# A change to a kernel

A Trainium2 kernel in raw Bass. Each change is traced through the code before it is run; then its result is given, and at the end why.

## The inputs

From the reference program:

~~~python
kernel_name = 'mk_gnn_preln_d1_gnn_r32_a22cc9'
_drawn_inputs = setup_inputs
def setup_inputs(seed: int=0):
    np.random.seed(seed)
    _w = jnp.asarray
    def _rec_inputs():
        import jax
        import jax.numpy as jnp
        _gk = jax.random.key(seed)
        x = -0.000202 + 1 * jax.random.normal(jax.random.fold_in(_gk, 1), (50000, 128), jnp.float32)
        src = jax.random.randint(jax.random.fold_in(_gk, 2), (25000,), 0, 50000, jnp.int32)
        dst = jnp.minimum((50000 * jax.random.uniform(jax.random.fold_in(_gk, 3), (25000,)) ** 2.0).astype(jnp.int32), 49999)
        _o = jnp.argsort(dst, stable=True)
        src = src[_o]
        dst = dst[_o]
        edge_weight = jax.random.uniform(jax.random.fold_in(_gk, 12), (25000,), jnp.float32, 0.0, 0.999998)
        return (x, src, dst, edge_weight)
    x, src, dst, edge_weight = _rec_inputs()
    def _L0_gnn_setup():
        import jax, jax.numpy as jnp
        import numpy as np
        N, E, H = (50000, 25000, 128)
        LN_EPS = 1e-05
        def layer_norm(x, gamma, beta):
            mu = jnp.mean(x, axis=-1, keepdims=True)
            var = jnp.mean((x - mu) ** 2, axis=-1, keepdims=True)
            return (x - mu) * jax.lax.rsqrt(var + LN_EPS) * gamma + beta
        key = jax.random.key(seed)
        ks = jax.random.split(key, 8)
        sc = 1.0 / np.sqrt(2 * H)
        return {'x': jax.random.normal(ks[0], (N, H), dtype=jnp.float32), 'edge_index': jax.random.randint(ks[1], (2, E), 0, N, dtype=jnp.int64), 'edge_weights': jax.random.uniform(ks[2], (E,), dtype=jnp.float32), 'msg_w': jax.random.normal(ks[3], (2 * H, H), dtype=jnp.float32) * sc, 'msg_b': jnp.zeros((H,), jnp.float32), 'msg_g': jnp.ones((H,), jnp.float32), 'msg_beta': jnp.zeros((H,), jnp.float32), 'upd_w': jax.random.normal(ks[4], (2 * H, H), dtype=jnp.float32) * sc, 'upd_b': jnp.zeros((H,), jnp.float32), 'upd_g': jnp.ones((H,), jnp.float32), 'upd_beta': jnp.zeros((H,), jnp.float32), 'gate_w': jax.random.normal(ks[5], (H, 1), dtype=jnp.float32) / np.sqrt(H), 'gate_b': jnp.zeros((1,), jnp.float32)}
    _L0_gnn_all = _L0_gnn_setup()
    _L0_gnn_in = {k: v for k, v in _L0_gnn_all.items() if k in ('msg_w', 'msg_b', 'msg_g', 'msg_beta', 'upd_w', 'upd_b', 'upd_g', 'upd_beta', 'gate_w', 'gate_b')}
    del _L0_gnn_all
    return {'x': x, 'src': src, 'dst': dst, 'edge_weight': edge_weight, 'L0_gnn_msg_w': _L0_gnn_in['msg_w'], 'L0_gnn_msg_b': _L0_gnn_in['msg_b'], 'L0_gnn_msg_g': _L0_gnn_in['msg_g'], 'L0_gnn_msg_beta': _L0_gnn_in['msg_beta'], 'L0_gnn_upd_w': _L0_gnn_in['upd_w'], 'L0_gnn_upd_b': _L0_gnn_in['upd_b'], 'L0_gnn_upd_g': _L0_gnn_in['upd_g'], 'L0_gnn_upd_beta': _L0_gnn_in['upd_beta'], 'L0_gnn_gate_w': _L0_gnn_in['gate_w'], 'L0_gnn_gate_b': _L0_gnn_in['gate_b']}
def setup_inputs(seed=0):
    import zlib
    import numpy as np
    out = dict(_drawn_inputs(seed))
    spreads = {'L0_gnn_msg_b': (0.0, 0.659),
     'L0_gnn_msg_g': (1.0, 0.6),
     'L0_gnn_msg_beta': (0.0, 0.8),
     'L0_gnn_upd_b': (0.0, 0.1),
     'L0_gnn_upd_g': (1.0, 0.2),
     'L0_gnn_upd_beta': (0.0, 0.276)}
    factors = {}
    for name, (base, spread) in spreads.items():
        noise = np.random.default_rng([zlib.crc32(name.encode()), seed]).standard_normal(out[name].shape)
        drawn = base * np.exp(spread * noise) if base else spread * noise
        out[name] = jnp.asarray(drawn.astype(out[name].dtype))
    for name, factor in factors.items():
        out[name] = (out[name] * factor).astype(out[name].dtype)
    return out
~~~

## The kernel

This version passes the check below. Parts that the changes do not touch are left out, as marked.

~~~python
from contextlib import ExitStack
import concourse.bass as bass
from concourse import mybir
N, E, H = 50000, 25000, 128
P = 128
G = 4
NG = -(-N // (P * G))
LAST_BASE = N - P * G
J = 196
EG = J // G
EPAD = P * J
FULL = E // J
REST = E - FULL * J
WIDE = 112
RING = 32
EARLY = 5
AHEAD = 7
REFILLED = 36
STAGED = 14
DIRECT = EG - STAGED
EPS = 1e-5
FAR = float(1 << 20)
TINY = 1e-30
NO_NODE = 1 << 17
EUN = 8
XS = 8
BORDERS1, VIOLATIONS, FLAG, WEIGHTS, BORDERS2, TARGETS, MATRICES, MESSAGE_W, INDICES = 3, 7, 8, 15, 17, 18, 21, 27, 37
f32, bf16, i32 = mybir.dt.float32, mybir.dt.bfloat16, mybir.dt.int32
u32, u8 = mybir.dt.uint32, mybir.dt.uint8
ALU, ACT, AX = mybir.AluOpType, mybir.ActivationFunctionType, mybir.AxisListType
class Group:
    def __init__(self, at, turn=None, un=0, bases=None):
        self.at, self.turn, self.un, self.bases = at, turn, un, bases
    def back(self, k):
        return Group(self.at - k, self.turn, self.un, self.bases)
    def times(self, c, d=0):
        return c * self.at + d if self.turn is None else self.turn * (c * self.un) + (c * self.at + d)
    def rounds(self, c, d=0, ring=4):
        a = c * (self.at // ring) + d
        return a if self.turn is None else self.turn * (c * self.un // ring) + a
class Steps:
    def __init__(self, sem, per):
        self.sem, self.per, self.eng, self.g, self.n = sem, per, None, None, 0
    def begin(self, eng, g):
        self.eng, self.g, self.n = eng, g, 0
    def mark(self, ins):
        self.n += 1
        assert self.n <= self.per
        ins.then_inc(self.sem, 1)
    def wait(self):
        self.eng.wait_ge(self.sem, self.g.times(self.per, self.n))
    def after(self, eng, g, n=None):
        eng.wait_ge(self.sem, g.times(self.per, self.per if n is None else n))
def run_steps(eng, step, n_groups, skew, lead, un, first=0, beside=None, until=None):
    turns = ((n_groups - 1 if until is None else until) - lead) // un
    stop = lead + turns * un
    for s in range(first, lead):
        step(Group(s))
    with eng.Fori(0, turns) as i:
        bases = {}
        for u in range(un):
            step(Group(lead + u, i, un, bases))
    for s in range(stop, n_groups + skew):
        step(Group(s))
        if beside is not None and s >= n_groups:
            beside(Group(s - n_groups))
def straight_steps(step, n_groups, skew, first, beside=None):
    for s in range(first, n_groups + skew):
        step(Group(s))
        if beside is not None and s >= n_groups:
            beside(Group(s - n_groups))
def live(g, n_groups):
    return g.turn is not None or 0 <= g.at < n_groups
def beyond(g, n):
    return g.turn is not None or g.at >= n
def build(nc, x, src, dst, edge_weight, msg_w, msg_b, msg_g, msg_beta, upd_w, upd_b, upd_g, upd_beta,
          gate_w, gate_b, out):
    ctx = ExitStack()
    nc.disable_value_cache = True
    with ctx:
        def sb(name, shape, dt=f32):
            return ctx.enter_context(nc.sbuf_tensor(name, shape, dt))
        def sem(name):
            return ctx.enter_context(nc.semaphore(name))
        def sem4(name):
            return [sem(f"{name}{i}") for i in range(4)]
        sums_dram = nc.dram_tensor("running_sums", (EPAD, H), f32).ap()
        sorted_dram = nc.dram_tensor("sorted_edges", (EPAD, 4), i32).ap()
        staged_dram = nc.dram_tensor("staged_target_rows", (STAGED * P, G * H), f32).ap()
# ... lines 90 to 97 left out
        acc = sb("acc", [P, 4, G, H])
        at_ = sb("at", [P, 2, G * H])
# ... lines 100 to 104 left out
        be_msg = sb("be_msg", [P, H])
# ... lines 106 to 120 left out
        mv = sb("mv", [P, 4, 16, 2])
# ... lines 122 to 146 left out
        def pre(i, n=J):
            return prep[:, i * (J + 4):i * (J + 4) + n]
# ... lines 149 to 157 left out
        h_dst = xload
        TAIL_SLOT = EG - RING
# ... lines 160 to 168 left out
        pt = ctx.enter_context(nc.psum_tensor("pt", [P, 2, G * H], f32))
        pm = ctx.enter_context(nc.psum_tensor("pm", [P, G, H], f32))
        pa = ctx.enter_context(nc.psum_tensor("pa", [P, G * H], f32))
        py = ctx.enter_context(nc.psum_tensor("py", [P, 2, G, 2 * H], f32))
# ... lines 173 to 198 left out
        def stages(kind, names):
            return {n: Steps(sem(f"{kind}_{n}"), per) for n, per in names.items()}
# ... lines 201 to 218 left out
        ed = stages("edge", {**common, "stats": 4, "h": 2, "ht": 1, "flip": 2,
                             "gamma_m": 1,
                             "gate": 2,
                             "rest": 1,
                             "msgw": 1,
                             "sum": G,
# ... lines 225 to 228 left out
        def rows4(v):
            return v.rearrange("p (k h) -> p k h", h=H)
        def slot(g, part, n=G):
            a = (g.at % RING) * 2 * G * H + part * G * H
            return rows4(ring[:, a:a + n * H])
        def one_mark(L, eng, g, ins):
            L.begin(eng, g)
            L.mark(ins)
        def row_stats(L, g, rows, at):
            for m in range(rows.shape[1]):
                last = nc.vector.bn_stats(st[:, g.at % 4, at + m, :], rows[:, m, :])
            return last
        def aggregate(L, g, n):
            for m in range(n):
                last = nc.vector.bn_aggr(mv[:, (g.at + 1) % 4, m, :], st[:, g.at % 4, m, :])
            L.mark(last)
        def moment(L, g, n, which):
            s4 = (g.at + 1) % 4
            v = st[:, g.at % 4, 0:n, :]
            if which == 0:
                nc.vector.tensor_tensor(mv[:, s4, 0:n, 0], v[:, :, 1], v[:, :, 4], ALU.add)
                nc.vector.tensor_tensor(s_dif[:, 0:n], v[:, :, 1], v[:, :, 4], ALU.subtract)
                L.mark(nc.vector.tensor_tensor(s_var[:, 0:n], v[:, :, 2], v[:, :, 5], ALU.add))
            elif which == 1:
                L.mark(nc.vector.tensor_tensor(s_dif[:, 0:n], s_dif[:, 0:n], s_dif[:, 0:n], ALU.mult))
            else:
                L.mark(nc.vector.scalar_tensor_tensor(mv[:, s4, 0:n, 1], s_dif[:, 0:n], H / 4, s_var[:, 0:n],
                                                      ALU.mult, ALU.add))
        def logs(act, d, s, k, scale=1.0):
            one_mark(d["ln"], act, s, nc.scalar.activation(lnv[:, s.at % 4, 0:k], mv[:, s.at % 4, 0:k, 1], ACT.Ln,
                                                           bias=eps_col[:, :], scale=scale))
        def rstds(act, d, s, k):
            act.wait_ge(d["ln"].sem, s.times(1, 1))
            one_mark(d["rstd"], act, s, nc.scalar.activation(rs[:, s.at % 4, 0:k], lnv[:, s.at % 4, 0:k], ACT.Exp,
                                                             scale=-0.5))
        def minus_mean(dve, d, g, n, factor=-1.0):
            d["rstd"].after(dve, g.back(-1))
            s4 = (g.at + 1) % 4
            one_mark(d["nb"], dve, g, nc.vector.scalar_tensor_tensor(
                nb[:, s4, 0:n], mv[:, s4, 0:n, 0], factor, rs[:, s4, 0:n], ALU.mult, ALU.mult))
        def h_rows(g, dest, rows, at):
            s4 = (g.at + 1) % 4
            for m in range(rows.shape[1]):
                last = nc.scalar.activation(dest[:, m, :], rows[:, m, :], ACT.Relu, bias=nb[:, s4, at + m:at + m + 1],
                                            scale=rs[:, s4, at + m:at + m + 1])
            return last
        def squares(prod, slot, at, n=G, j=0, scale=float(H) ** -0.5):
            for k in range(n):
                last = nc.scalar.activation(junk[:, j, k, :], prod[:, k, 0:H], ACT.Square, scale=scale,
                                            accum_out=mv[:, slot, at + k, 1:2])
            return last
        def post(act, d, g, slot, at, n=G, scale=float(H) ** -0.5):
            d["upd"].after(act, g)
            squares(py[:, g.at % 2], slot, at, n, 0, scale)
            one_mark(d["post"], act, g, nc.scalar.activation(ge[:, g.at % 2, 0:n], py[:, g.at % 2, 0:n, H], ACT.Exp,
                                                             scale=-1.0))
        def gates(act, g, which):
            L, b = ed["gate"], g.at % 4
            if which == 0:
                ed["post"].after(act, g)
                L.begin(act, g)
                L.mark(nc.scalar.activation(e1[:, b, :], ge[:, g.at % 2, :], ACT.Ln, bias=1.0))
            else:
                L.wait()
                L.mark(nc.scalar.activation(gt[:, b, :], e1[:, b, :], ACT.Exp, scale=-1.0))
        def gated_relu(act, d, g, n=G, first=0, done=True):
            if first == 0:
                d["beta"].after(act, g)
            for k in range(first, n):
                last = nc.scalar.activation(t_buf[:, g.at % 4, k, :], t_buf[:, g.at % 4, k, :], ACT.Relu,
                                            scale=gt[:, g.at % 4, k:k + 1])
            if done:
                one_mark(d["relu"], act, g, last)
        def gain(dve, d, g, which, n=G):
            L, b = d["gain"], g.at % 4
            if which == 0:
                d["post"].after(dve, g)
                L.begin(dve, g)
                L.mark(nc.vector.tensor_scalar(e1[:, b, 0:n], ge[:, g.at % 2, 0:n], 1.0, None, ALU.add))
            elif which == 1:
                L.wait()
                L.mark(nc.vector.reciprocal(gt[:, b, 0:n], e1[:, b, 0:n]))
            else:
                L.wait()
                L.mark(nc.vector.tensor_scalar(omg[:, b, 0:n], gt[:, b, 0:n], -1.0, 1.0, ALU.mult, ALU.add))
        def mix_row(g, k, h, xr, dest):
            return nc.vector.scalar_tensor_tensor(dest[:, k, :], h[:, k, :], omg[:, g.at % 4, k:k + 1], xr[:, k, :],
                                                  ALU.mult, ALU.add)
        def over_rows(v, n=G):
            return v[:, :].unsqueeze(1).to_broadcast([P, n, H])
        def by_std(t, prod, slot, at, row, op=ALU.mult, n=G, before_last=None):
            for k in range(n):
                if k == n - 1 and before_last is not None:
                    before_last()
                last = nc.vector.scalar_tensor_tensor(t[:, k, :], prod[:, k, 0:H], rs[:, slot, at + k:at + k + 1],
                                                      row[:, :], ALU.mult, op)
            return last
        def beta(dve, d, g, t, by, n=G):
            d["gamma"].after(dve, g)
            one_mark(d["beta"], dve, g, nc.vector.tensor_tensor(t, t, over_rows(by, n), ALU.add))
        def final(eng, vec, d, g, dest, n=G):
            d["mix"].after(eng, g)
            d["relu"].after(eng, g)
            one_mark(d["final"], eng, g, vec.tensor_tensor(dest, dest, t_buf[:, g.at % 4, 0:n, :], ALU.add))
        block = ctx.enter_context(nc.Block(no_gpsimd_drain=True))
        @block.sync
        def _(sp):
            sp.wait_ge(s_memset, 1)
            def edge_column(dest, a, landed):
                for lo, hi in ((0, WIDE), (WIDE, FULL)):
                    sp.dma_start(dest[lo:hi, :], a[lo * J:hi * J].rearrange("(p j) -> p j", j=J)).then_inc(landed, 16)
                sp.dma_start(dest[FULL:FULL + 1, 0:REST], a[FULL * J:E].rearrange("(p j) -> p j", p=1)
                             ).then_inc(landed, 16)
            edge_column(dst_i, dst, s_dst)
            def base(g):
                return LAST_BASE if g.turn is None and g.at == NG - 1 else g.times(P * G)
            def rows(t, g):
                b = base(g)
                v = t[b:b + P * G, :] if g.turn is None else t[bass.ds(b, P * G), :]
                return v.rearrange("(p k) h -> p k h", k=G)
            def node_step(s):
# ... lines 350 to 360 left out
                if s.turn is not None and s.at in (lead + 1, lead + 5):
                    i = (s.at - lead) // 4
                    sp.wait_ge(s_bounced[i], s.turn * (G * 16) + G * 16)
                    sp.dma_start(staged_dram[bass.ds(s.turn * (2 * P) + i * P, P), :], bounce[i]).then_inc(s_staged[i], 16)
            lead = NG - 1 - 4 * STAGED
            node_step(Group(0))
# ... lines 367 to 374 left out
            def edge_step(g):
                ed["sum"].after(sp, g)
                c = g.times(G)
                v = sums_v[:, c:c + G, :] if g.turn is None else sums_v[:, bass.ds(c, G), :]
                sp.dma_start(v, acc[:, g.at % 4]).then_inc(s_sums[g.at % 4], 16)
                i = g.at - 3 - (DIRECT - RING)
                if g.turn is None and 0 <= i < STAGED:
                    q = i + DIRECT
                    ed["mix"].after(sp, Group(q - RING))
                    for b in range(2):
                        sp.wait_ge(s_staged[b], 16 * STAGED // 2)
                    if i >= 4:
                        sp.wait_ge(s_reload[i % 4], 16 * (i // 4))
                    sp.dma_start(slot(Group(q), 1), staged_dram[i * P:(i + 1) * P, :].rearrange("p (k h) -> p k h", k=G)
                                 ).then_inc(s_reload[i % 4], 16)
# ... lines 390 to 396 left out
        def _(pool):
# ... lines 398 to 406 left out
            nc.gpsimd.affine_select(out=above[:, :], in_=ones[:, :], compare_op=ALU.is_gt, fill=0.0, base=0,
                                    pattern=[[-1, P]], channel_multiplier=1).then_inc(s_const, 1)
            pool.wait_ge(s_prep, FLAG)
            unordered = pool.value_load(flag_i[0:1, 0:1], min_val=0, max_val=1)
            with pool.If(unordered > 0):
# ... lines 412 to 429 left out
            def gather(dest, rows, idx, s):
                pool.indirect_dma_start(out=dest, out_offset=None, in_=rows,
                                        in_offset=bass.IndirectOffsetOnAxis(ap=idx, axis=0),
                                        **(if_tail if rows is x else {})).then_inc(s, 16)
            def scatter(rows, idx, s):
                pool.indirect_dma_start(out=out, out_offset=bass.IndirectOffsetOnAxis(ap=idx, axis=0),
                                        in_=rows, in_offset=None, **if_tail).then_inc(s, 16)
            def gather_src(g, k):
                if k == 0 and g >= 4:
                    pool.wait_ge(s_gsrc[g % 4], G * 16 * (g // 4))
                c = g * G + k
                gather(slot(Group(g), 0)[:, k, :], x, src_i[:, c:c + 1], s_gsrc[g % 4])
            def gather_dst(g, k):
                if k == 0 and g >= 4:
                    pool.wait_ge(s_gdst[g % 4], G * 16 * (g // 4))
                c = g * G + k
                gather(slot(Group(g), 1)[:, k, :], x, gidx[:, c:c + 1], s_gdst[g % 4])
            pool.wait_ge(s_prep, BORDERS2)
            pool.wait_ge(s_e, 6 * 16)
            for g in range(EARLY):
                for k in range(G):
                    gather_src(g, k)
            pool.wait_ge(s_prep, TARGETS)
            prefetch = [(part, g, k) for g in range(RING)
                        for part in ((gather_dst,) if g < EARLY else (gather_src, gather_dst)) for k in range(G)]
# ... lines 455 to 476 left out
            for i in range(4):
                pool.wait_ge(s_st[i], 16 * len(range(i, NG, 4)))
            pool.wait_ge(s_prep, INDICES)
            refilled = 0
            for g in range(EG):
                if g == EG - 2:
                    for i in range(4):
                        pool.wait_ge(s_sums[i], 16 * len(range(i, EG, 4)))
                    gather(tail_f, sums_dram, tidx[:, 2:3], s_tf)
                pool.wait_ge(ed["final"].sem, g + 1)
                ed["flip"].after(pool, Group(min(g + 6, EG - 1)))
                for k in range(G):
                    c = g * G + k
                    scatter(o[:, g % 4, k, :], sidx[:, c:c + 1], s_scat[g % 4])
                upto = min(len(refills), (g + 1) * len(refills) // REFILLED + 1)
                for part, q, k in refills[refilled:upto]:
                    if k == 0 and part is gather_src:
# ... lines 494 to 505 left out
        def _(dve):
            prep_n = [0]
            def link(ins):
                prep_n[0] += 1
                ins.then_inc(s_prep, 1)
                dve.wait_ge(s_prep, prep_n[0])
# ... lines 512 to 519 left out
            def node_rows(s):
                g = s.back(4)
                fin, new = live(g, NG), live(s, NG)
                if fin:
                    gain(dve, nd, g, 0)
                if new:
                    dve.wait_ge(s_x[s.at % XS], s.rounds(16, 16, XS))
                    L = nd["stats"]
                    row_stats(L, s, xload[:, s.at % XS, 0:1], 0)
                if fin:
                    gain(dve, nd, g, 1)
                if new:
                    row_stats(L, s, xload[:, s.at % XS, 1:2], 1)
                if fin:
                    gain(dve, nd, g, 2)
                if live(s.back(1), NG):
                    minus_mean(dve, nd, s.back(1), G)
                if new:
                    L.begin(dve, s)
                    L.mark(row_stats(L, s, xload[:, s.at % XS, 2:4], 2))
                if fin:
                    if beyond(g, 4):
                        dve.wait_ge(s_st[g.at % 4], g.rounds(16))
                    nd["rstd"].after(dve, s)
                    one_mark(nd["gamma"], dve, g, by_std(t_buf[:, g.at % 4], py[:, g.at % 2], s.at % 4, G, g_upd, ALU.mult, G,
                                                         L.wait if new else None))
                elif new:
                    L.wait()
                if new:
                    aggregate(L, s, G)
                if fin:
                    nd["gain"].after(dve, g)
                    for k in range(G):
                        last = mix_row(g, k, hrow[:, g.at % 4], xload[:, g.at % XS], o[:, g.at % 4])
                    one_mark(nd["mix"], dve, g, last)
                    beta(dve, nd, g, t_buf[:, g.at % 4], be_upd)
            def node_sum(s):
                f = s.back(6)
                if live(f, NG):
                    final(dve, nc.vector, nd, f, o[:, f.at % 4])
            def node_step(s):
                node_rows(s)
                node_sum(s)
            def border_columns():
                link(nc.vector.tensor_copy(dst_f, dst_i[:, :]))
                nc.vector.tensor_scalar(dbf, ones[:, :], dst_f[:, 0:1], None, ALU.mult)
                link(nc.vector.tensor_scalar(dbl, ones[:, :], dst_f[:, J - 1:J], None, ALU.mult))
# ... lines 567 to 580 left out
            with dve.If(unordered > 0):
                fall = [0]
                def flink(ins, n=None):
                    fall[0] += 1
                    ins.then_inc(s_fall, 1)
                    dve.wait_ge(s_fall, fall[0] if n is None else n)
                nc.vector.memset(keys[:, E:EPAD], float(NO_NODE))
                nc.vector.memset(rec[:, :], 0)
# ... lines 589 to 671 left out
                                         ALU.subtract, ALU.mult))
            link(nc.vector.tensor_scalar(sizes, sizes, TINY, None, ALU.max))
            link(nc.vector.reciprocal(sizes, sizes))
            link(nc.vector.tensor_tensor(be_msg[:, :], be_msg[:, :], sizes, ALU.mult))
            assert prep_n[0] == MESSAGE_W, prep_n
            def edge_step(s, node=None):
                g, m = s.back(7), s.back(4)
                fin, new, summing = live(g, EG), live(s, EG), live(m, EG)
                if fin:
                    ed["gate"].after(dve, g)
                    one_mark(ed["rest"], dve, g, nc.vector.tensor_scalar(omg[:, g.at % 4, :], gt[:, g.at % 4, :], -1.0, 1.0,
                                                                         ALU.mult, ALU.add))
                f = s.back(8)
                if live(f, EG):
                    final(dve, nc.vector, ed, f, o[:, f.at % 4])
                if new:
                    dve.wait_ge(s_gsrc[s.at % 4], s.rounds(G * 16, G * 16))
                    L = ed["stats"]
                    row_stats(L, s, slot(s, 0), 0)
                if live(s.back(1), EG):
                    minus_mean(dve, ed, s.back(1), 2 * G, -0.5)
                q = s.back(3)
                if live(q, EG):
                    if beyond(q, 4):
                        dve.wait_ge(s_sums[q.at % 4], q.rounds(16))
                    ed["rstd"].after(dve, s)
                    one_mark(ed["gamma_m"], dve, q, by_std(acc[:, q.at % 4], pm, s.at % 4, 2 * G, be_msg, ALU.add))
                if node is not None:
                    node_rows(node)
                if fin:
                    ed["rstd"].after(dve, s)
                    one_mark(ed["gamma"], dve, g, by_std(t_buf[:, g.at % 4], py[:, g.at % 2], s.at % 4, 3 * G, g_upd))
                    beta(dve, ed, g, t_buf[:, g.at % 4], be_upd)
# ... lines 705 to 714 left out
                    one_mark(ed["msgw"], dve, q, nc.vector.scalar_tensor_tensor(
                        acc[:, q.at % 4], acc[:, q.at % 4], 0.0, weights.unsqueeze(2).to_broadcast([P, G, H]),
                        ALU.max, ALU.mult))
# ... lines 718 to 720 left out
                    ed["rest"].after(dve, g)
                    if beyond(g, 4):
                        dve.wait_ge(s_scat[g.at % 4], g.rounds(16 * G))
                    else:
                        dve.wait_ge(s_st[g.at], 16 * len(range(g.at, NG, 4)))
                if summing:
                    ed["msgw"].after(dve, m)
                    before = acc[:, (m.at - 1) % 4, G - 1, :]
                    S = ed["sum"]
                    S.begin(dve, m)
                for k in range(G):
                    if summing:
                        if k:
                            S.wait()
                        S.mark(nc.vector.scalar_tensor_tensor(acc[:, m.at % 4, k, :], before, cont_wb[:, m.at * 2 * G + k:m.at * 2 * G + k + 1],
                                                              acc[:, m.at % 4, k, :], ALU.mult, ALU.add))
                        before = acc[:, m.at % 4, k, :]
                    if fin:
                        last = mix_row(g, k, h_dst[:, (g.at + NG) % XS], slot(g, 1), o[:, g.at % 4])
                    if new and k in (0, 2):
                        L.wait()
                        moment(L, s, 2 * G, k // 2)
                if fin:
                    one_mark(ed["mix"], dve, g, last)
                if new:
                    L.wait()
                    moment(L, s, 2 * G, 2)
                if s.turn is None and s.at == 0:
                    link(nc.vector.scalar_tensor_tensor(cnt, is_first, col[:, 12:13], cnt, ALU.mult, ALU.add))
                    nc.vector.tensor_scalar(col[:, 14:15], col[:, 12:13], 0.0, None, ALU.is_gt)
# ... lines 751 to 761 left out
                elif s.turn is None and s.at == 2:
                    cw_v = cont_wb[:, :].rearrange("p (g a k) -> p g a k", a=2, k=G)
                    nc.vector.tensor_copy(cw_v[:, :, 0, :], cont[:, 0:J].rearrange("p (g k) -> p g k", k=G))
                    nc.vector.tensor_copy(cw_v[:, :, 1, :], cnt.rearrange("p (g k) -> p g k", k=G))
                    nc.vector.tensor_scalar(col[:, 18:19], col[:, 17:18], -1.0, 1.0, ALU.mult, ALU.add)
                    link(nc.vector.tensor_scalar(is_first, is_first, -1.0, 1.0, ALU.mult, ALU.add))
                elif s.turn is None and s.at == 3:
                    nc.vector.memset(acc[:, 3, G - 1, :], 0.0)
                    nc.vector.tensor_tensor(col[:, 19:20], col[:, 18:19], col[:, 14:15], ALU.mult)
                    link(nc.vector.tensor_tensor(ok, ok, is_first, ALU.mult))
                    nc.vector.tensor_scalar(col[:, 20:21], col[:, 19:20], -FAR, FAR, ALU.mult, ALU.add)
                    link(nc.vector.scalar_tensor_tensor(ok, dst_f, float(N), ok, ALU.is_lt, ALU.mult))
                elif s.turn is None and s.at == 4:
                    link(nc.vector.tensor_scalar(ok, ok, -FAR, FAR, ALU.mult, ALU.add))
                    nc.vector.tensor_tensor(sidx[:, :], dst_f, ok, ALU.add)
                    nc.vector.tensor_tensor(tidx[:, 1:2], dst_f[:, 0:1], col[:, 20:21], ALU.add)
                    nc.vector.tensor_copy(tidx[:, 0:1], dst_f[:, 0:1])
                    link(nc.vector.scalar_tensor_tensor(tidx[:, 2:3], col[:, 10:11], -1.0, tidx[:, 2:3], ALU.add, ALU.add))
                    assert prep_n[0] == INDICES, prep_n
# ... lines 781 to 785 left out
            def tail_step(s):
                L = tl["stats"]
# ... lines 788 to 806 left out
            ed["final"].after(dve, Group(EG - 1))
            dve.wait_ge(tl["rstd"].sem, 2)
            one_mark(tl["gamma"], dve, z, nc.vector.scalar_tensor_tensor(
                t_buf[:, 0, 0, :], py[:, 0, 0, 0:H], tail_rs[:, 1:2], g_upd[:, :], ALU.mult, ALU.mult))
# ... lines 811 to 813 left out
        def _(act):
# ... lines 815 to 823 left out
            nc.scalar.preload_act_table_set("natural_log_exp_and_others")
            act.wait_ge(s_prep, BORDERS1)
            def evacuate(d, g, dest, source, func, stage, flip):
                d[flip].after(act, g)
                one_mark(d[stage], act, g, nc.scalar.activation(dest, source, func))
# ... lines 829 to 849 left out
            def node_h(s):
                g = s.back(1)
                if live(g, NG):
                    nd["nb"].after(act, g)
                    one_mark(nd["h"], act, g, h_rows(g, hrow[:, g.at % 4], xload[:, g.at % XS], 0))
            def node_post(s):
                if live(s.back(3), NG):
                    post(act, nd, s.back(3), (s.at + 1) % 4, G)
            def edge_step(s, node=None):
                if live(s.back(1), EG):
                    ed["stats"].after(act, s.back(1))
                if live(s.back(7), EG):
                    ed["post"].after(act, s.back(7))
                if live(s.back(3), EG):
                    ed["square_m"].after(act, s.back(3))
                logs(act, ed, s, 4 * G, 1.0 / H)
                rstds(act, ed, s, 4 * G)
                if node is not None and live(node.back(4), NG):
                    if live(node.back(1), NG):
                        nd["stats"].after(act, node.back(1))
                    nd["post"].after(act, node.back(4))
                    logs(act, nd, node, 2 * G)
                    rstds(act, nd, node, 2 * G)
                g = s.back(2)
                if live(g, EG):
                    ed["flip"].after(act, g, 1)
                    if g.turn is None and g.at == 0:
                        for b in range(2):
                            act.wait_ge(s_staged[b], 16 * STAGED // 2)
                    nc.scalar.activation(ht_src[:, g.at % 2, :], pt[:, 0, :], ACT.Copy)
                    ed["flip"].after(act, g)
                    one_mark(ed["ht"], act, g, nc.scalar.activation(ht_dst[:, (g.at + NG) % 4, :], pt[:, 1, :], ACT.Copy))
                if node is not None:
                    n = node.back(2)
                    if live(n, NG):
                        evacuate(nd, n, ht_dst[:, n.at % 4, :], pt[:, n.at % 2, :], ACT.Copy, "ht", "flip")
                    if live(node.back(6), NG):
                        gated_relu(act, nd, node.back(6))
                g = s.back(5)
                if live(g, EG):
                    evacuate(ed, g, at_[:, g.at % 2, :], pa[:, :], ACT.Copy, "at", "aflip")
                if live(s.back(6), EG):
                    post(act, ed, s.back(6), (s.at + 1) % 4, 3 * G, G, 1.0)
                g = s.back(1)
                if live(g, EG):
                    ed["nb"].after(act, g)
                    H_ = ed["h"]
                    H_.begin(act, g)
                    H_.mark(h_rows(g, hrow[:, (g.at + NG) % 4], slot(g, 0), 0))
                if node is not None:
                    node_h(node)
                if live(s.back(6), EG):
                    gates(act, s.back(6), 0)
                if live(g, EG):
                    H_.mark(h_rows(g, h_dst[:, (g.at + NG) % XS], slot(g, 1), G))
                if node is not None:
                    node_post(node)
                if live(s.back(6), EG):
                    gates(act, s.back(6), 1)
                if live(s.back(7), EG):
                    ed["gate"].after(act, s.back(7))
                    gated_relu(act, ed, s.back(7))
                if live(s.back(2), EG):
                    ed["msg"].after(act, s.back(2))
                    one_mark(ed["square_m"], act, s.back(2), squares(pm, (s.at + 1) % 4, 2 * G, G, 1, 1.0))
            run_steps(act, node_step, NG, 0, 9, 8)
            for s in range(6):
                edge_step(Group(s), Group(NG + s))
            z = Group(0)
            def tail_std(n):
                nc.scalar.activation(tail_ln[:, n:n + 1], tail_mv[:, n, 1:2], ACT.Ln, bias=eps_col[:, :]
                                     ).then_inc(tl["ln"].sem, 1)
                act.wait_ge(tl["ln"].sem, n + 1)
                nc.scalar.activation(tail_rs[:, n:n + 1], tail_ln[:, n:n + 1], ACT.Exp, scale=-0.5
                                     ).then_inc(tl["rstd"].sem, 1)
            def tail_step(s):
                if s.at == 3:
                    tl["stats"].after(act, z)
                    tail_std(0)
                elif s.at == 5:
                    tl["nb"].after(act, z)
                    one_mark(tl["h"], act, z, nc.scalar.activation(tail_h, tail_x, ACT.Relu, bias=tail_nb[:, :],
                                                                   scale=tail_rs[:, 0:1]))
# ... lines 933 to 943 left out
        def _(pe):
            def flip(dest, rows):
                for k in range(rows.shape[1]):
                    last = nc.tensor.transpose(dest[:, k * H:(k + 1) * H], rows[:, k, :], ident[:, :])
                return last
            def put_bias(dest, lo, hi):
                n = dest.shape[1]
                nc.tensor.matmul(dest, ones3[:, :], bias3[:, lo:hi].unsqueeze(1).to_broadcast([3, n, hi - lo]),
                                 start=True, stop=False)
            def spread(dest, column_spread):
                return nc.tensor.matmul(dest, column_spread, ident[:, :], start=True, stop=True)
            pe.wait_ge(s_const, 2)
            pe.wait_ge(s_prep, BORDERS1)
            spread(pm[:, 0, :], dbf).then_inc(s_prep_pe, 1)
            pe.wait_ge(s_prep, VIOLATIONS)
            nc.tensor.matmul(pm[0:1, 2, 0:1], col[:, 2:3], ones[:, 0:1], start=True, stop=True).then_inc(s_prep_pe, 1)
            pe.wait_ge(s_prep, BORDERS2)
            spread(pm[:, 0, :], dbf)
            spread(pm[:, 1, :], dbl).then_inc(s_prep_pe, 1)
            def node_step(s):
                g = s.back(1)
# ... lines 965 to 973 left out
                        put_bias(py[:, g.at % 2, k:k + 2, 0:H + 1], H, 2 * H + 1)
                    for k in range(G):
                        last = nc.tensor.matmul(py[:, g.at % 2, k, 0:H + 1], ht_dst[:, g.at % 4, k * H:(k + 1) * H],
                                                w_u1[:, :], start=False, stop=k % 2 == 1)
                    one_mark(nd["upd"], pe, g, last)
            def edge_step(s):
                g = s.back(5)
                if live(g, EG):
                    ed["sum"].after(pe, g)
                    one_mark(ed["aflip"], pe, g, flip(pa[:, :], acc[:, g.at % 4]))
                g = s.back(2)
                if live(g, EG):
                    ed["ht"].after(pe, g)
                    if beyond(g, 1):
                        ed["gamma_m"].after(pe, g.back(1))
                    if g.turn is None and g.at == 0:
                        pe.wait_ge(s_prep, MESSAGE_W)
                    put_bias(pm[:, :, :], 0, H)
                    for k in range(G):
                        nc.tensor.matmul(pm[:, k, :], ht_src[:, g.at % 2, k * H:(k + 1) * H], w_all[:, 0, :],
                                         start=False, stop=False)
                        last = nc.tensor.matmul(pm[:, k, :], ht_dst[:, (g.at + NG) % 4, k * H:(k + 1) * H], w_all[:, 1, :],
                                                start=False, stop=k == G - 1)
                    one_mark(ed["msg"], pe, g, last)
                g = s.back(1)
                if live(g, EG):
                    ed["h"].after(pe, g, 1)
                    one_mark(ed["flip"], pe, g, flip(pt[:, 0, :], hrow[:, (g.at + NG) % 4]))
                g = s.back(5)
                if live(g, EG):
                    if beyond(g, 2):
                        ed["gamma"].after(pe, g.back(2))
                    else:
                        nd["gamma"].after(pe, Group(NG - 1))
                    ed["at"].after(pe, g)
                    for k in range(0, G, 2):
                        put_bias(py[:, g.at % 2, k:k + 2, 0:H + 1], H, 2 * H + 1)
                    for k in range(G):
                        nc.tensor.matmul(py[:, g.at % 2, k, 0:H], at_[:, g.at % 2, k * H:(k + 1) * H], w_all[:, 3, :],
                                         start=False, stop=False)
                        last = nc.tensor.matmul(py[:, g.at % 2, k, 0:H + 1], ht_dst[:, (g.at + NG) % 4, k * H:(k + 1) * H],
                                                w_u1[:, :], start=False, stop=k % 2 == 1)
                    one_mark(ed["upd"], pe, g, last)
                g = s.back(1)
                if live(g, EG):
                    ed["h"].after(pe, g)
                    ed["flip"].begin(pe, g)
                    ed["flip"].n = 1
                    ed["flip"].mark(flip(pt[:, 1, :], h_dst[:, (g.at + NG) % XS]))
            node_step(Group(0))
            node_step(Group(1))
            pe.wait_ge(s_prep, MATRICES)
            nc.tensor.matmul(pm[:, 2, 0:1], carry_m[:, :], col[:, 9:10], start=True, stop=True)
            nc.tensor.matmul(pm[:, 2, 1:2], m2, col[:, 10:11], start=True, stop=True).then_inc(s_prep_pe, 1)
            pe.wait_ge(s_b3, 16)
            pe.wait_ge(s_prep, WEIGHTS)
            run_steps(pe, node_step, NG, 2, 9, 8, first=2, beside=edge_step)
            straight_steps(edge_step, EG, 5, 2)
            z = Group(0)
            nc.tensor.matmul(pm[:, 0, :], carry_m[:, :], acc[:, (EG - 1) % 4, G - 1, :], start=True, stop=True
                             ).then_inc(tl["msg"].sem, 1)
            tl["h"].after(pe, z)
            nc.tensor.transpose(pt[:, 0, 0:H], tail_h, ident[:, :]).then_inc(tl["flip"].sem, 1)
            pe.wait_ge(tl["sum"].sem, 1)
            nc.tensor.transpose(pa[:, 0:H], tail_a, ident[:, :]).then_inc(tl["aflip"].sem, 1)
# ... lines 1039 to 1044 left out
INPUTS = ["x", "src", "dst", "edge_weight"] + ["L0_gnn_" + n for n in (
    "msg_w", "msg_b", "msg_g", "msg_beta", "upd_w", "upd_b", "upd_g", "upd_beta", "gate_w", "gate_b")]
def kernel(**inputs):
# ... lines 1048 to 1052 left out
    for name in INPUTS:
        a = np.ascontiguousarray(inputs[name])
        arrays[f"in_{name}"] = a
        args.append(nc.dram_tensor(f"in_{name}", a.shape, mybir.dt.from_np(a.dtype), kind="ExternalInput").ap())
    out = nc.dram_tensor("out", (N, H), f32, kind="ExternalOutput").ap()
# ... lines 1058 to 1061 left out
~~~

## The check

Each version is built for the chip and then run in the instruction-level simulator with its race detector on. The run must end, and the outputs must be finite and agree with the reference within bounds. A version can fail by a data race, a semaphore race, a deadlock, NaN or inf, wrong values, a read of memory that it has not written, or a refusal by the build. The simulator fills memory that was never written with NaN and refuses most reads of bytes that still belong to an earlier tile.

## Change 1, to the kernel above

~~~diff
--- before.py
+++ after.py
@@ -14,17 +14,18 @@
 WIDE = 112
 RING = 32
 EARLY = 5
-AHEAD = 7
+AHEAD = 6
 REFILLED = 36
 STAGED = 14
 DIRECT = EG - STAGED
+HELD = EG - 3
 EPS = 1e-5
 FAR = float(1 << 20)
 TINY = 1e-30
 NO_NODE = 1 << 17
 EUN = 8
 XS = 8
-BORDERS1, VIOLATIONS, FLAG, WEIGHTS, BORDERS2, TARGETS, MATRICES, MESSAGE_W, INDICES = 3, 7, 8, 15, 17, 18, 21, 27, 37
+BORDERS1, VIOLATIONS, FLAG, WEIGHTS, BORDERS2, TARGETS, MATRICES, MESSAGE_W, INDICES = 3, 7, 8, 15, 17, 18, 21, 27, 38
 f32, bf16, i32 = mybir.dt.float32, mybir.dt.bfloat16, mybir.dt.int32
 u32, u8 = mybir.dt.uint32, mybir.dt.uint8
 ALU, ACT, AX = mybir.AluOpType, mybir.ActivationFunctionType, mybir.AxisListType
@@ -69,6 +70,11 @@
         step(Group(s))
         if beside is not None and s >= n_groups:
             beside(Group(s - n_groups))
+def edge_back(s, k):
+    g = s.at - k
+    if s.at < EG or g < HELD:
+        return s.back(k)
+    return Group(g - 1 if s.at > EG and g > HELD else -1)
 def live(g, n_groups):
     return g.turn is not None or 0 <= g.at < n_groups
 def beyond(g, n):
@@ -484,7 +490,7 @@
                         pool.wait_ge(s_sums[i], 16 * len(range(i, EG, 4)))
                     gather(tail_f, sums_dram, tidx[:, 2:3], s_tf)
                 pool.wait_ge(ed["final"].sem, g + 1)
-                ed["flip"].after(pool, Group(min(g + 6, EG - 1)))
+                ed["flip"].after(pool, Group(min(g + 5, EG - 1)))
                 for k in range(G):
                     c = g * G + k
                     scatter(o[:, g % 4, k, :], sidx[:, c:c + 1], s_scat[g % 4])
@@ -675,27 +681,28 @@
             link(nc.vector.tensor_tensor(be_msg[:, :], be_msg[:, :], sizes, ALU.mult))
             assert prep_n[0] == MESSAGE_W, prep_n
             def edge_step(s, node=None):
-                g, m = s.back(7), s.back(4)
+                g, m = edge_back(s, 6), edge_back(s, 3)
                 fin, new, summing = live(g, EG), live(s, EG), live(m, EG)
                 if fin:
                     ed["gate"].after(dve, g)
                     one_mark(ed["rest"], dve, g, nc.vector.tensor_scalar(omg[:, g.at % 4, :], gt[:, g.at % 4, :], -1.0, 1.0,
                                                                          ALU.mult, ALU.add))
-                f = s.back(8)
+                f = edge_back(s, 7)
                 if live(f, EG):
                     final(dve, nc.vector, ed, f, o[:, f.at % 4])
                 if new:
                     dve.wait_ge(s_gsrc[s.at % 4], s.rounds(G * 16, G * 16))
                     L = ed["stats"]
                     row_stats(L, s, slot(s, 0), 0)
-                if live(s.back(1), EG):
-                    minus_mean(dve, ed, s.back(1), 2 * G, -0.5)
-                q = s.back(3)
+                if live(edge_back(s, 1), EG):
+                    minus_mean(dve, ed, edge_back(s, 1), 2 * G, -0.5)
+                q = edge_back(s, 3)
                 if live(q, EG):
                     if beyond(q, 4):
                         dve.wait_ge(s_sums[q.at % 4], q.rounds(16))
-                    ed["rstd"].after(dve, s)
-                    one_mark(ed["gamma_m"], dve, q, by_std(acc[:, q.at % 4], pm, s.at % 4, 2 * G, be_msg, ALU.add))
+                    scaled = s.back(1) if q.at == HELD else s
+                    ed["rstd"].after(dve, scaled)
+                    one_mark(ed["gamma_m"], dve, q, by_std(acc[:, q.at % 4], pm, scaled.at % 4, 2 * G, be_msg, ALU.add))
                 if node is not None:
                     node_rows(node)
                 if fin:
@@ -724,24 +731,25 @@
                     else:
                         dve.wait_ge(s_st[g.at], 16 * len(range(g.at, NG, 4)))
                 if summing:
-                    ed["msgw"].after(dve, m)
                     before = acc[:, (m.at - 1) % 4, G - 1, :]
                     S = ed["sum"]
                     S.begin(dve, m)
                 for k in range(G):
+                    if fin:
+                        last = mix_row(g, k, h_dst[:, (g.at + NG) % XS], slot(g, 1), o[:, g.at % 4])
+                        if k == G - 1:
+                            one_mark(ed["mix"], dve, g, last)
                     if summing:
                         if k:
                             S.wait()
+                        else:
+                            ed["msgw"].after(dve, m)
                         S.mark(nc.vector.scalar_tensor_tensor(acc[:, m.at % 4, k, :], before, cont_wb[:, m.at * 2 * G + k:m.at * 2 * G + k + 1],
                                                               acc[:, m.at % 4, k, :], ALU.mult, ALU.add))
                         before = acc[:, m.at % 4, k, :]
-                    if fin:
-                        last = mix_row(g, k, h_dst[:, (g.at + NG) % XS], slot(g, 1), o[:, g.at % 4])
                     if new and k in (0, 2):
                         L.wait()
                         moment(L, s, 2 * G, k // 2)
-                if fin:
-                    one_mark(ed["mix"], dve, g, last)
                 if new:
                     L.wait()
                     moment(L, s, 2 * G, 2)
@@ -765,13 +773,12 @@
                     nc.vector.tensor_copy(cw_v[:, :, 1, :], cnt.rearrange("p (g k) -> p g k", k=G))
                     nc.vector.tensor_scalar(col[:, 18:19], col[:, 17:18], -1.0, 1.0, ALU.mult, ALU.add)
                     link(nc.vector.tensor_scalar(is_first, is_first, -1.0, 1.0, ALU.mult, ALU.add))
+                    link(nc.vector.memset(acc[:, 3, G - 1, :], 0.0))
                 elif s.turn is None and s.at == 3:
-                    nc.vector.memset(acc[:, 3, G - 1, :], 0.0)
                     nc.vector.tensor_tensor(col[:, 19:20], col[:, 18:19], col[:, 14:15], ALU.mult)
                     link(nc.vector.tensor_tensor(ok, ok, is_first, ALU.mult))
                     nc.vector.tensor_scalar(col[:, 20:21], col[:, 19:20], -FAR, FAR, ALU.mult, ALU.add)
                     link(nc.vector.scalar_tensor_tensor(ok, dst_f, float(N), ok, ALU.is_lt, ALU.mult))
-                elif s.turn is None and s.at == 4:
                     link(nc.vector.tensor_scalar(ok, ok, -FAR, FAR, ALU.mult, ALU.add))
                     nc.vector.tensor_tensor(sidx[:, :], dst_f, ok, ALU.add)
                     nc.vector.tensor_tensor(tidx[:, 1:2], dst_f[:, 0:1], col[:, 20:21], ALU.add)
@@ -856,12 +863,12 @@
                 if live(s.back(3), NG):
                     post(act, nd, s.back(3), (s.at + 1) % 4, G)
             def edge_step(s, node=None):
-                if live(s.back(1), EG):
-                    ed["stats"].after(act, s.back(1))
-                if live(s.back(7), EG):
-                    ed["post"].after(act, s.back(7))
-                if live(s.back(3), EG):
-                    ed["square_m"].after(act, s.back(3))
+                if live(edge_back(s, 1), EG):
+                    ed["stats"].after(act, edge_back(s, 1))
+                if live(edge_back(s, 6), EG):
+                    ed["post"].after(act, edge_back(s, 6))
+                if live(edge_back(s, 3), EG):
+                    ed["square_m"].after(act, edge_back(s, 3))
                 logs(act, ed, s, 4 * G, 1.0 / H)
                 rstds(act, ed, s, 4 * G)
                 if node is not None and live(node.back(4), NG):
@@ -870,7 +877,7 @@
                     nd["post"].after(act, node.back(4))
                     logs(act, nd, node, 2 * G)
                     rstds(act, nd, node, 2 * G)
-                g = s.back(2)
+                g = edge_back(s, 2)
                 if live(g, EG):
                     ed["flip"].after(act, g, 1)
                     if g.turn is None and g.at == 0:
@@ -885,12 +892,12 @@
                         evacuate(nd, n, ht_dst[:, n.at % 4, :], pt[:, n.at % 2, :], ACT.Copy, "ht", "flip")
                     if live(node.back(6), NG):
                         gated_relu(act, nd, node.back(6))
-                g = s.back(5)
+                g = edge_back(s, 4)
                 if live(g, EG):
                     evacuate(ed, g, at_[:, g.at % 2, :], pa[:, :], ACT.Copy, "at", "aflip")
-                if live(s.back(6), EG):
-                    post(act, ed, s.back(6), (s.at + 1) % 4, 3 * G, G, 1.0)
-                g = s.back(1)
+                if live(edge_back(s, 5), EG):
+                    post(act, ed, edge_back(s, 5), (s.at + 1) % 4, 3 * G, G, 1.0)
+                g = edge_back(s, 1)
                 if live(g, EG):
                     ed["nb"].after(act, g)
                     H_ = ed["h"]
@@ -898,20 +905,20 @@
                     H_.mark(h_rows(g, hrow[:, (g.at + NG) % 4], slot(g, 0), 0))
                 if node is not None:
                     node_h(node)
-                if live(s.back(6), EG):
-                    gates(act, s.back(6), 0)
+                if live(edge_back(s, 5), EG):
+                    gates(act, edge_back(s, 5), 0)
                 if live(g, EG):
                     H_.mark(h_rows(g, h_dst[:, (g.at + NG) % XS], slot(g, 1), G))
                 if node is not None:
                     node_post(node)
-                if live(s.back(6), EG):
-                    gates(act, s.back(6), 1)
-                if live(s.back(7), EG):
-                    ed["gate"].after(act, s.back(7))
-                    gated_relu(act, ed, s.back(7))
-                if live(s.back(2), EG):
-                    ed["msg"].after(act, s.back(2))
-                    one_mark(ed["square_m"], act, s.back(2), squares(pm, (s.at + 1) % 4, 2 * G, G, 1, 1.0))
+                if live(edge_back(s, 5), EG):
+                    gates(act, edge_back(s, 5), 1)
+                if live(edge_back(s, 6), EG):
+                    ed["gate"].after(act, edge_back(s, 6))
+                    gated_relu(act, ed, edge_back(s, 6))
+                if live(edge_back(s, 2), EG):
+                    ed["msg"].after(act, edge_back(s, 2))
+                    one_mark(ed["square_m"], act, edge_back(s, 2), squares(pm, (s.at + 1) % 4, 2 * G, G, 1, 1.0))
             run_steps(act, node_step, NG, 0, 9, 8)
             for s in range(6):
                 edge_step(Group(s), Group(NG + s))
@@ -977,11 +984,11 @@
                                                 w_u1[:, :], start=False, stop=k % 2 == 1)
                     one_mark(nd["upd"], pe, g, last)
             def edge_step(s):
-                g = s.back(5)
+                g = edge_back(s, 4)
                 if live(g, EG):
                     ed["sum"].after(pe, g)
                     one_mark(ed["aflip"], pe, g, flip(pa[:, :], acc[:, g.at % 4]))
-                g = s.back(2)
+                g = edge_back(s, 2)
                 if live(g, EG):
                     ed["ht"].after(pe, g)
                     if beyond(g, 1):
@@ -995,11 +1002,11 @@
                         last = nc.tensor.matmul(pm[:, k, :], ht_dst[:, (g.at + NG) % 4, k * H:(k + 1) * H], w_all[:, 1, :],
                                                 start=False, stop=k == G - 1)
                     one_mark(ed["msg"], pe, g, last)
-                g = s.back(1)
+                g = edge_back(s, 1)
                 if live(g, EG):
                     ed["h"].after(pe, g, 1)
                     one_mark(ed["flip"], pe, g, flip(pt[:, 0, :], hrow[:, (g.at + NG) % 4]))
-                g = s.back(5)
+                g = edge_back(s, 4)
                 if live(g, EG):
                     if beyond(g, 2):
                         ed["gamma"].after(pe, g.back(2))
@@ -1014,7 +1021,7 @@
                         last = nc.tensor.matmul(py[:, g.at % 2, k, 0:H + 1], ht_dst[:, (g.at + NG) % 4, k * H:(k + 1) * H],
                                                 w_u1[:, :], start=False, stop=k % 2 == 1)
                     one_mark(ed["upd"], pe, g, last)
-                g = s.back(1)
+                g = edge_back(s, 1)
                 if live(g, EG):
                     ed["h"].after(pe, g)
                     ed["flip"].begin(pe, g)
~~~

### Trace

1. The hunks in order.
 - Constants: AHEAD 7→6, new HELD = 49 - 3 = 46, INDICES 37→38.
 - New `edge_back(s, k)`, which maps a step to the group of stage k.
 - Pool: the scatter pacing wait goes from flip(g+6) to flip(g+5).
 - Vector `edge_step`: fin is stage 6, sum stage 3, final stage 7. gamma_m may use the previous step's `rs` slot. The mix row moves before the sum row, and the msgw wait moves into k = 0.
 - Vector setup: the `acc[:, 3, G-1]` memset moves to the end of step 2 with a link, and steps 3 and 4 of the index work merge.
 - Scalar `edge_step`: all stages go through `edge_back`, including the three waits ahead of `logs`. Evacuate is stage 4, post and gates stage 5, relu stage 6.
 - Tensor `edge_step`: aflip and upd are stage 4, and the others go through `edge_back`.

2. `edge_back` by hand, with EG = 49. For s < 49 it is plain s-k. At s = 49, k = 1, 2, 3 give g = 48, 47, 46, all ≥ 46, and `s.at > EG` is false, so all return Group(-1). k = 4 gives 45. At s = 50: k=1→48, k=2→47, k=3→46, k=4→-1, k=5→45. At s = 51: k=4→46, k=5→-1, k=6→45. Step 49 is thus a bubble for groups 46 to 48. Group 48 then meets stage 4 at step 53, stage 6 at 55, stage 7 at 56. Tensor runs `straight_steps(edge_step, EG, 5, 2)`, last s = 53, so its stage 4 covers group 48. Every group meets each stage once.

3. Is the prep count right? Step 2 gains one link (the memset). The merged step 3 keeps the three `ok` links and the `tidx` link. The total rises by one, 37→38, and the assert moves with it. This closes.

4. Does the sum of m = 0 at step 3 find its seed? `before = acc[:, -1 % 4 = 3, G - 1, :]` was zeroed at the end of step 2, and the link waits for it. That row of slot 3 is first overwritten by q = 3 at step 6. `cont_wb` is copied in step 2 before that link. For later m, msgw(m) is now issued after sum(m-1) and waited on before sum(m). Closed by `ed["msgw"].after(dve, m)`.

5. Does a steady step close a cycle or reuse a slot early? At s = 20: Vector gamma(14) needs rstd(20), from Scalar logs(20), which needs post(14) in Scalar step 19, which needs upd(14) in Tensor step 18, which needs sum(14) of Vector step 17. All go backwards in step number. py[g%2]: upd(14) waits gamma(12), Vector step 18, whose inputs come from step 17 and earlier. `pa`: aflip(15) follows upd(14), which waited at(14). `ht_dst` slot (g+98)%4 is read at stages 2 and 4 and rewritten at stage 2 of g+4, after post(g) waited upd(g). No cycle and no early reuse.

6. Handover from nodes: edge post(0) is in Scalar step 5, into mv[2, 12:16]. Node logs ended by s = 1. Edge gates(0) writes gt[0] in step 5, and the node relu of group 96 that read gt[0] was in step 4. t_buf[0] gets gamma(0) in step 6, after final(96) in step 4. Closed.

7. Pool: scatter g waits for final(g), Vector step g+7, and flip(g+5), Tensor step g+6. That is no later than before. The uses of AHEAD are in lines left out.

8. `rs` slots around the bubble. Squares of group 46 run in Scalar step 48 into mv[(48+1)%4 = 1, 8:12]. `logs` of step 49 reads mv[1, 0:16] and fills rs[1]. gamma_m(46) runs in Vector step 50 with `scaled = s.back(1)` = 49, slot 1, which is the right one. Group 47: squares at step 50 into slot 3, gamma_m at 51, slot 3. The indices are right.

9. Group 48's statistics: `moment` in Vector step 48 writes `mv[:, s4, 0:n, ...]` with s4 = 49 % 4 = 1. minus_mean(48) runs in Vector step 50, waits rstd of Group(49) and reads rs[1]. So the values must come from Scalar `logs` of step 49. What orders that read after the moments? The wait is `if live(edge_back(s, 1), EG): ed["stats"].after(...)`. At s = 49 `edge_back` is -1, so `live` is false and no wait is issued. Yet `logs(act, ed, s, 4 * G, 1.0 / H)` is unconditional. Before the change s.back(1) = 48 gave the wait stats ≥ 49·4. The wait on stats(48) now comes in step 50, after the read.

10. Could another wait cover it? Apart from those on ln(48) and on the first mark of gate(43), both Scalar's own, Scalar's waits in step 48 are stats(47), post(42), square_m(45), flip(46), aflip(44), upd(43), nb(47), post(43), gate(42), beta(42) and msg(46). Step 49 adds only post(43) before `logs`. On Vector, the latest of these sources in step 48 are nb(47), gamma_m(45) (through msg(46)) and beta(42). All are issued before the `for k in range(G)` loop whose k = 0 and k = 2 calls and trailing call write mv[1]. aflip(44) reaches back only to sum(44), Vector step 47. Nothing orders moments(48) before the Scalar read. `ed["ln"]` is Scalar's own mark. So mv[1, 0:8] is written by Vector and read by Scalar unordered.

11. The same bubble drops `ed["square_m"].after` for group 46 at s = 49, since `edge_back(s, 3)` is -1. `squares` of 46, the last Scalar work of step 48, leaves accumulator outputs in mv[1, 8:12], and `logs` reads them next on the same engine. Only post(43), marked earlier, is waited on. The Trainium skill's VectorE page reports a ScalarE accumulator output read stale by the next op without a semaphore. This is a second unordered pair.

12. Is Scalar step 49 really run? Its edge loop past s = 5 is in lines left out. However, `rstd` has one mark per step, and minus_mean(48) waits for count 50, so a skipped step 49 would break that count and leave rs[1] stale. The printed lines need it.

13. Weighing: the steady pipeline, counts and slots close. The hole is at s = 49, where the group remapping also removes the waits for data that the unconditional `logs` still consumes. It lies on every run of the program and needs no special input. The missing order leads to a race report before any value comparison. mv[1] holds finite older values, so NaN is not expected. The forecast is a data race on `mv`.

Verdict before the run: it fails with a data race (chance of passing: 6 in 100).

### Result

The version failed with a data race.

~~~text
RaceCondition: Single-core race (core 0)
READ(mv) without proper synchronization with prior op WRITE(mv) which is DVE instruction #3807, but this READ is only synchronized with DVE instructions through #3789.
Prior Instruction I-5342 : DVE TensorScalarPtr wait:S[edge_stats]>=195 out=[dt.float32@mv_set+33:[[128, 128], [2, 8]]] in=[dt.float32@s_dif_set:[[8, 128], [1, 8]], 32, dt.float32@s_var_set:[[8, 128], [1, 8]]] op0=AluOpType.mult reverse0=False op1=AluOpType.add reverse1=False apply_transpose=False is_tensor_scalar_addr=False is_scalar_tensor_tensor=True is_tensor_tensor_scan=False negate_second_output=False  update:S[edge_stats]++1
Current Instruction I-8131 : ACT Activation wait:S[edge_post]>=44 out=[dt.float32@lnv_set+16:[[64, 128], [1, 16]]] in=[dt.float32@mv_set+33:[[128, 128], [2, 16]], dt.float32@eps_col_set:[[1, 128], [1, 1]], 0.0078125, 0] func=ActivationFunctionType.Ln  update:S[edge_ln]++1
~~~

## Trying a fix

Step 9 found the reported race: `mv_set+33` is slot 1, the sum `edge_stats` 195 precedes the mark of count 196 for group 48, and ACT waits only `edge_post` 44. Step 11 found its twin on `square_m`. Step 49 needs both waits while its other stages stay idle.

~~~diff
--- before.py
+++ after.py
@@ -864,10 +864,11 @@
                     post(act, nd, s.back(3), (s.at + 1) % 4, G)
             def edge_step(s, node=None):
-                if live(edge_back(s, 1), EG):
-                    ed["stats"].after(act, edge_back(s, 1))
+                if live(s.back(1), EG):
+                    ed["stats"].after(act, s.back(1))
                 if live(edge_back(s, 6), EG):
                     ed["post"].after(act, edge_back(s, 6))
-                if live(edge_back(s, 3), EG):
-                    ed["square_m"].after(act, edge_back(s, 3))
+                squared = s.back(3) if s.at == EG else edge_back(s, 3)
+                if live(squared, EG):
+                    ed["square_m"].after(act, squared)
                 logs(act, ed, s, 4 * G, 1.0 / H)
                 rstds(act, ed, s, 4 * G)
~~~

At step 49 ACT now waits for stats(48), marked in Vector step 48, and square_m(46), marked in Scalar step 48, so both lie behind and no cycle forms. Step 50 must not wait for square_m(47), which it produces itself; `edge_back` still gives 46 there. No mark count changes. The remaining risk is a hidden fault in the merged preparation, the tail or a left-out line, which weighs less than the closed orders. Chance of passing: 84 in 100.

The patched version passed the check.

The run confirms that no race is left that the check sees. The patched version was not run on a chip. It cures the fault by restoring the two waits at step 49; the bubble and the remapped stages stay. The `square_m` hunk was not tested alone and is not proven by the pass. "while its other stages stay idle" is false: at s = 49 Scalar still runs `evacuate` of group 45, `post` of 44 and `gated_relu` of 43.

## Why change 1 failed

A read on another engine must be ordered after the write, by its own wait or through other waits; the rule is from the code and the message. At s = 49 `edge_back(s, 1)` gives Group(-1), so the wait for stats(48) was dropped while `logs` still read slot 1 of `mv`. Before the change, plain `s.back(k)` let the waits ahead of `logs` follow the groups produced in the step before, and the unconditional read was covered at every step.

A chip could be harmed too: the Trainium skill's overview says the engines run independently apart from semaphores, so the Ln can take old moments, which reach group 48's `rs` and `nb`. Not run on a chip.

The trace in hindsight. The forecast was right. Step 9 decided it and step 10 excluded other cover.

Step 5 is false in "whose inputs come from step 17 and earlier": gamma(12) in Vector step 18 waits `ed["rstd"].after(dve, s)`, made in Scalar step 18, whose waits ahead of `logs` reach step 17. Its "All go backwards in step number" is false of the first link: gamma(14) in Vector step 20 waits for rstd(20) of Scalar step 20, whose waits ahead of `logs` reach step 19. No cycle follows.

Step 6 is false in "Node logs ended by s = 1": `live(node.back(4), NG)` with node 98+s holds through s = 3. Post(0) at s = 5 is still later.

Step 10 is false in saying that the k = 2 call writes mv[1]: `moment` with `which == 1` writes only `s_dif`. The k = 0 call writes the means and the trailing call the variances, so the race stands.

Step 12 rested on left-out lines; the printed Ln into `lnv_set+16`, slot 1, fits Scalar step 49. Step 7 left `AHEAD` open, and its step numbers miss the bubble: final(g) of groups 46 to 48 is in Vector step g+8, and flip(48), awaited for g = 43, is in Tensor step 50, g+7. The scatter is still held no later than before.

Step 11's second fault, the lost `square_m` wait for group 46, was not reported; the patched version does not have it.

To carry over. When a schedule gains a bubble step by remapping stages to groups, check each unconditional operation at that step: its waits, or an order reached through others, must cover the producers of what it reads, here the previous step's groups, not the stages that skip.
